# A change to a kernel

A Trainium2 kernel in raw Bass. Each change is traced through the code before it is run; then its result is given, and at the end why.

## The inputs

From the reference program:

~~~python
kernel_name = 'mk_lm_tower_d4_tok_ids1024_r4_d367ae'
~~~

The reference program's inputs, by name, type and shape:

~~~text
x: int32 [16, 128]
L0_tok_level_emb: float32 [32, 256]
L0_attn_query_mat: float32 [256, 16, 64]
L0_attn_key_mat: float32 [256, 16, 64]
L0_attn_value_mat: float32 [256, 16, 64]
L0_attn_linear_m1: float32 [1024, 256]
L0_ffn_qw: float32 [256, 256]
L0_ffn_qb: float32 [256]
L0_ffn_kw: float32 [256, 64]
L0_ffn_kb: float32 [64]
L0_ffn_vw: float32 [256, 64]
L0_ffn_vb: float32 [64]
L0_ffn_ow: float32 [256, 256]
L0_ffn_ob: float32 [256]
L0_ffn_gate_w: float32 [256, 8]
L0_ffn_w1: float32 [8, 256, 512]
L0_ffn_w2: float32 [8, 512, 256]
L0_ffn_norm1_w: float32 [256]
L0_ffn_norm2_w: float32 [256]
L1_attn_Wq: float32 [256, 256]
L1_attn_bq: float32 [256]
L1_attn_Wk: float32 [256, 256]
L1_attn_bk: float32 [256]
L1_attn_Wv: float32 [256, 256]
L1_attn_bv: float32 [256]
L1_attn_Wo: float32 [256, 256]
L1_attn_bo: float32 [256]
L1_attn_W1: float32 [256, 1024]
L1_attn_b1: float32 [1024]
L1_attn_W2: float32 [1024, 256]
L1_attn_b2: float32 [256]
L1_attn_g1: float32 [256]
L1_attn_beta1: float32 [256]
L1_attn_g2: float32 [256]
L1_attn_beta2: float32 [256]
L1_ffn_w1: float32 [1024, 256]
L1_ffn_conv_w: float32 [1024, 1, 3]
L1_ffn_conv_b: float32 [1024]
L1_ffn_w2: float32 [256, 1024]
L2_attn_q: float32 [256]
L2_attn_k: float32 [256]
L2_attn_log_decay: float32 [16]
L2_attn_norm_weight: float32 [256]
L2_attn_o_w: float32 [256, 256]
L2_ffn_gate_w: bfloat16 [32, 256]
L2_ffn_bias: float32 [32]
L2_ffn_W1: bfloat16 [32, 256, 128]
L2_ffn_W3: bfloat16 [32, 256, 128]
L2_ffn_W2: bfloat16 [32, 128, 256]
L2_ffn_sw1: bfloat16 [128, 256]
L2_ffn_sw3: bfloat16 [128, 256]
L2_ffn_sw2: bfloat16 [256, 128]
L3_attn_in_proj_w: float32 [256, 768]
L3_attn_in_proj_b: float32 [768]
L3_attn_short_w: float32 [256, 1, 3]
L3_attn_short_b: float32 [256]
L3_attn_fw1: float32 [1, 64]
L3_attn_fb1: float32 [64]
L3_attn_fw2: float32 [64, 128]
L3_attn_fb2: float32 [128]
L3_attn_fw3: float32 [128, 512]
L3_attn_fb3: float32 [512]
L3_attn_out_w: float32 [256, 256]
L3_attn_out_b: float32 [256]
L3_ffn_gate_w: float32 [256, 8]
L3_ffn_gate_b: float32 [8]
L3_ffn_expert_w: float32 [8, 256, 256]
L3_ffn_expert_b: float32 [8, 256]
~~~

## The kernel

This version passes the check below. Parts that the changes do not touch are left out, as marked.

~~~python
from contextlib import ExitStack
import numpy as np
import concourse.bass as bass
from concourse import mybir
from concourse.alu_op_type import AluOpType as ALU
ACT = mybir.ActivationFunctionType
F32 = mybir.dt.float32
BF16 = mybir.dt.bfloat16
F32R = mybir.dt.float32r
I32 = mybir.dt.int32
U32 = mybir.dt.uint32
AX_X = mybir.AxisListType.X
B, S, D = 16, 128, 256
P = 128
TILES = B
KT = D // P
LANES = 2
HEADSTART = 16
CHUNK = 4
CHUNKS = TILES // CHUNK
# ... lines 21 to 37 left out
def shape_constants():
# ... lines 39 to 55 left out
    im0 = im.copy()
    im0[:, 0] = 0.0
    nyquist = np.cos(np.pi * i)
    packed = im.copy()
    packed[:, 0] = nyquist
    re1 = re.copy()
# ... lines 62 to 74 left out
SIGNALS = [
    "biased", "blocks", "branch", "clipped", "combined", "converted", "counts", "den", "diag",
    "expert_done", "first_tap", "hidden", "hidden_ps", "high", "highest", "k_apart", "kept",
    "last_T", "last_rows", "last_turned", "level", "logits", "low", "masked", "middle_tap",
    "moments", "moments_b", "moments_c", "normed", "o", "oT", "oT_ps", "onehot", "ones_set", "out",
# ... lines 80 to 82 left out
    "shifted_var_c", "silu", "squares", "stats", "stats_b", "stats_c", "stored", "taps", "top",
    "top_ps", "turned", "unit", "unit_ps", "v1", "weighed", "x", "x2", "xT", "x_bo", "xn", "y_ps",
]
class Signal:
    def __init__(self, sem):
        self.sem, self.base = sem, HEADSTART
    def nth(self, n):
        return n + (self.base + 1)
    def before(self, n):
        return n + (self.base + 1 - LANES)
    def advance(self, n):
        self.base += n
class Loads:
    def __init__(self, sem):
        self.sem, self.count = sem, 0
    def more(self, n=1):
        self.count += n
    def all(self):
        return 16 * self.count
def scratch(nc, ctx, phase):
    def sb(name, shape, dt=F32):
        return ctx.enter_context(nc.sbuf_tensor(f"{phase}_{name}", shape, dt))
    def ps(name, shape, dt=F32):
        return ctx.enter_context(nc.psum_tensor(f"{phase}_{name}", shape, dt))
# ... lines 107 to 113 stand in the diff
                if valid(u - lag):
# ... lines 115 to 122 stand in the diff
    for o, x in zip(out, blocks):
        last = nc.tensor.transpose(o, x, ident[0:x.shape[0], 0:x.shape[0]])
    return last
def level_tables(nc, k):
    with ExitStack() as ctx:
        sb, ps = scratch(nc, ctx, "level_tables")
        tok = sb("tok", [B, S], I32)
        tokf = sb("tokf", [B, S])
        opens, closes = sb("opens", [B, S]), sb("closes", [B, S])
        depth, low, high = sb("depth", [B, S]), sb("low", [B, S]), sb("high", [B, S])
        level = sb("level", [B, S])
        emb = sb("emb", [LEVELS, D])
        stats, mom = sb("stats0", [LEVELS, 6]), sb("mom0", [LEVELS, 2])
        rstd = sb("rstd0", [LEVELS, 1])
        xn = sb("xn0", [LEVELS, D])
        xnT = sb("xnT0", [P, KT, LEVELS])
        qT = sb("qT0", [P, 8, LEVELS])
        k_pairs = sb("k_pairs", [P, 8, 2 * LEVELS])
        v_quads = sb("v_quads", [P, 4, 2, P])
        turned = ps("turned0", [P, 512])
        q_ps, k_ps, v_ps = (ps(n, [P, 8, LEVELS]) for n in ("q_ps", "k_ps", "v_ps"))
        s_ps = ps("s_ps", [LEVELS, 512])
        m_ps = ps("m_ps", [P, 4, D])
        wq, wk, wv, m1 = (k.region_a[:, n * 2048:(n + 1) * 2048] for n in range(4))
# ... lines 147 to 149 left out
        C, sig = k.const, k.sig
        with nc.Block() as block:
# ... lines 152 to 164 left out
            def _(dve):
                link = k.chain(dve)
                dve.wait_ge(k.load_small.sem, k.load_small.all())
# ... lines 168 to 210 left out
            def _(pe):
                pe.wait_ge(k.load_small.sem, k.load_small.all())
# ... lines 213 to 219 left out
                pe.wait_ge(k.load_a.sem, k.load_a.all())
# ... lines 221 to 239 left out
            def _(act):
                act.wait_ge(sig("turned").sem, sig("turned").nth(0))
                nc.scalar.copy(xnT[:], turned[:, 0:KT * LEVELS].rearrange("p (t l) -> p t l", t=KT)
# ... lines 243 to 246 left out
                nc.scalar.copy(k.score_rows[:], s_ps[:])
        for name in ("moments", "level", "shifted_var", "rstd", "xn", "turned", "xT", "proj", "blocks", "qk", "scores", "out"):
            sig(name).advance(1)
def rsqrt(nc, pool, k, out, in_, scale, eps, t):
    nc.gpsimd.tensor_scalar(out, in_, scale, eps, ALU.mult, ALU.add).then_inc(k.sig("shifted_var").sem, 1)
    pool.wait_ge(k.sig("shifted_var").sem, k.sig("shifted_var").nth(t))
    return nc.gpsimd.tensor_tensor(out, out, spread(k.minus_half[0:out.shape[0], 0:1], out.shape), ALU.pow)
def level_attention(nc, k):
    DEPTH = 2 * LANES
    with ExitStack() as ctx:
        sb, ps = scratch(nc, ctx, "level_attention")
# ... lines 258 to 267 left out
        C, sig = k.const, k.sig
        all_levels = lambda ap: spread(ap.unsqueeze(2), [P, HEADS, LEVELS])
        all_heads = lambda ap: spread(ap.unsqueeze(1), [P, HEADS, LEVELS])
        def run(eng, ops):
            def of_tile(op):
                return lambda i, v: op(v % DEPTH, i * DEPTH + v)
            pipelined(eng, TILES // DEPTH, DEPTH, 0, [(lag, of_tile(op)) for lag, op in ops])
        with nc.Block() as block:
# ... lines 276 to 345 left out
            def _(act):
                def keep_levels(r, t):
                    act.wait_ge(sig("turned").sem, sig("turned").nth(t))
                    nc.scalar.copy(onehotT[:, r, :], small_ps[r][0:LEVELS, 0:P]).then_inc(sig("xT").sem, 1)
# ... lines 350 to 352 left out
                def keep_weights(r, t):
                    act.wait_ge(sig("pT_ps").sem, sig("pT_ps").nth(t))
                    nc.scalar.copy(wT[:, r], turn_ps[r % LANES][:]).then_inc(sig("pT").sem, 1)
                def store_rows(r, t):
                    act.wait_ge(sig("out").sem, sig("out").nth(t))
                    nc.scalar.copy(k.h[:, t, :], small_ps[r][:, 256:512]).then_inc(sig("stored").sem, 1)
# ... lines 359 to 365 left out
        for name in ("onehot", "turned", "xT", "counts", "scores", "masked", "top", "shifted", "probs",
                     "weighed", "den", "recip", "normed", "pT_ps", "pT", "out", "stored"):
            sig(name).advance(TILES)
# ... lines 369 to 385 left out
def load_gqa(k, sp):
# ... lines 387 to 394 left out
    for to, source in pairs:
        sp.dma_start(to, source).then_inc(k.load_b.sem, 16)
    k.load_b.more(len(pairs))
def load_mha(k, sp):
# ... lines 399 to 408 left out
    for to, source in pairs:
        sp.dma_start(to, source, allow_slow_non_contiguous=True).then_inc(k.load_a.sem, 16)
    k.load_a.more(len(pairs))
def repeat_heads(nc, k):
    w = attention_weights(k.region_b)
    r4 = lambda ap: ap.rearrange("p (g r d) -> p g r d", g=4, r=4)
    with nc.Block() as block:
        @block.gpsimd
        def _(pool):
            pool.wait_ge(k.load_b.sem, k.load_b.all())
            for to, raw in ((w["wqk"][:, 0, D:], w["k_raw"][:, 0, :]), (w["wqk"][:, 1, D:], w["k_raw"][:, 1, :]),
                            (w["wv"][:, 0, :], w["v_raw"][:, 0, :]), (w["wv"][:, 1, :], w["v_raw"][:, 1, :]),
                            (w["bqk"][:, D:], w["kb_raw"]), (w["bv"], w["vb_raw"])):
                n = raw.shape[0]
                nc.gpsimd.tensor_copy(r4(to), spread(raw.rearrange("p (g d) -> p g d", g=4).unsqueeze(2),
# ... lines 424 to 428 left out
def self_attention(nc, k, rope):
# ... lines 430 to 432 left out
    with ExitStack() as ctx:
        sb, ps = scratch(nc, ctx, ("mha" if rope else "gqa"))
# ... lines 435 to 463 left out
        C, sig = k.const, k.sig
# ... lines 465 to 467 left out
        def run(eng, ops):
            def of_tile(op):
                return lambda i, v: op(v % LANES, v % DEPTH, i * DEPTH + v)
            pipelined(eng, TILES // DEPTH, DEPTH, 0, [(lag, of_tile(op)) for lag, op in ops])
        with nc.Block() as block:
            @block.vector
            def _(dve):
# ... lines 475 to 507 left out
                def rotate(n, r, t):
# ... lines 509 to 514 left out
                    nc.vector.tensor_tensor(qk[:, n], qk_raw[:, n], spread(C("cos").unsqueeze(1), [P, 2, D]),
                                            ALU.mult).then_inc(sig("rotated").sem, 1)
                def keys_apart(n, r, t):
                    dve.wait_ge(sig("qT").sem, sig("qT").nth(t))
                    for f in range(KT):
                        last = nc.vector.tensor_tensor(
                            k_apart[:, n, f],
                            spread(a_ps[n][:, P * (KT + f):P * (KT + f + 1)].unsqueeze(1), [P, GROUP, P]),
                            spread(C("headmask").unsqueeze(2), [P, GROUP, P]), ALU.mult)
# ... lines 524 to 527 left out
                def shift(n, r, t):
                    dve.wait_ge(sig("top").sem, sig("top").nth(t))
                    nc.vector.tensor_tensor(e[:, n], score_ps[:], spread(top[:, n].unsqueeze(2), [P, HEADS, P]),
                                            ALU.subtract).then_inc(sig("shifted").sem, 1)
                def sum_exponents(n, r, t):
# ... lines 533 to 537 left out
                    nc.vector.tensor_copy(by_head(share[:, n]), spread(den[:, n].unsqueeze(2), [P, HEADS, HD])
# ... lines 539 to 559 left out
                dve.wait_ge(loads.sem, loads.all())
# ... lines 561 to 570 left out
            def _(pool):
                def inverse_root(source, shifted, done, out, variance, eps):
                    def op(n, r, t):
                        pool.wait_ge(sig(source).sem, sig(source).nth(t))
# ... lines 575 to 596 left out
                pool.wait_ge(loads.sem, loads.all())
# ... lines 598 to 607 left out
            def _(pe):
# ... lines 609 to 686 left out
                pe.wait_ge(loads.sem, loads.all())
# ... lines 688 to 692 left out
            def _(act):
                def keep_xT(n, r, t):
# ... lines 695 to 700 left out
                    else:
                        nc.scalar.copy(xT[:, n], turn(a_ps[n])).then_inc(sig("xT").sem, 1)
# ... lines 703 to 705 left out
                def keep_probs(q):
                    def op(n, r, t):
                        act.wait_ge(sig("pT_ps").sem, sig("pT_ps").nth(t * 4 + q))
                        bank = (a_ps, b_ps)[q % 2][n]
                        nc.scalar.copy(eT[:, n, 4 * q:4 * q + 4, :], bank[:].rearrange("p (m q) -> p m q", m=4)
                                       ).then_inc(sig("pT").sem, 1)
                    return op
                def keep_qT(n, r, t):
                    act.wait_ge(sig("qkT_ps").sem, sig("qkT_ps").nth(t))
                    nc.scalar.copy(qT[:, n], turn(a_ps[n])).then_inc(sig("qT").sem, 1)
                def keep_share(n, r, t):
                    act.wait_ge(sig("share_ps").sem, sig("share_ps").nth(t))
                    nc.scalar.copy(share_T[:, n], turn(b_ps[n])).then_inc(sig("share_T").sem, 1)
# ... lines 719 to 722 left out
                def keep_last(n, r, t):
# ... lines 724 to 730 left out
                    else:
                        nc.scalar.copy(last_T[:, n], turn(b_ps[n])).then_inc(sig("last_T").sem, 1)
                def keep_logits(n, r, t):
                    act.wait_ge(sig("logits").sem, sig("logits").nth(t))
                    nc.scalar.copy(k.xT[:, :, bass.ds(t * P, P)], last_T[:, n])
                    nc.scalar.copy(k.logits[:, t, 0:8], b_ps[n][:, 0:8]).then_inc(sig("stored").sem, 1)
                act.wait_ge(loads.sem, loads.all())
                ops = [(2, exponents), (2, keep_probs(0)), (2, keep_probs(1)), (1, keep_qT),
                       (2, keep_probs(2)), (2, keep_probs(3)), (2, keep_share)]
                run(act, ops + ([(0, keep_xT), (2, keep_last)] if rope else
# ... lines 741 to 746 left out
        for name in names:
            sig(name).advance(TILES)
        for name in ("pT_ps", "pT"):
            sig(name).advance(4 * TILES)
def route(nc, k, experts, chosen, capacity, biased):
    with ExitStack() as ctx:
        sb, ps = scratch(nc, ctx, f"route{experts}")
# ... lines 754 to 761 left out
        C, sig = k.const, k.sig
        gates = k.gates[:, :, 0:experts]
        flat = lambda x: x[:].rearrange("p t e -> p (t e)")
        with nc.Block() as block:
# ... lines 766 to 775 left out
            def _(dve):
# ... lines 777 to 781 left out
                if biased:
                    dve.wait_ge(k.load_small.sem, k.load_small.all())
                    link(nc.vector.tensor_tensor(choice[:], probs[:], spread(bias[:].unsqueeze(1), shape), ALU.add))
# ... lines 785 to 793 left out
                iota = spread(C("iota")[:, 0:experts].unsqueeze(1), shape)
                for j in range(chosen):
                    to = hit if j else picked
                    link(nc.vector.tensor_tensor(to[:], iota, spread(indexf[:, :, j:j + 1], shape), ALU.is_equal))
# ... lines 798 to 810 left out
                link(nc.vector.tensor_tensor(hit[:], hit[:], spread(total[:].unsqueeze(2), shape), ALU.mult))
# ... lines 812 to 816 left out
                nc.tensor.matmul(flat(rank_ps), C("before"), flat(picked), start=True, stop=False)
                nc.tensor.matmul(flat(rank_ps), C("ones"), flat(earlier), start=False,
                                 stop=True).then_inc(sig("ranks").sem, 1)
        for name in ("probs", "picked", "ranks"):
            sig(name).advance(1)
def experts(nc, k, count, w1, w2, gated, target, hidden_bias, prefetch):
    F = 4
    WIDE = CHUNK * P
    with ExitStack() as ctx:
        sb, ps = scratch(nc, ctx, f"experts{count}")
# ... lines 827 to 829 left out
        y_ps = [ps(f"y_ps{n}", [P, CHUNK, D]) for n in range(2)]
        sig = k.sig
        rounds = count // LANES
        unit_order = [(n, c) for n in range(LANES) for c in range(CHUNKS)]
        PER = len(unit_order)
        with nc.Block() as block:
# ... lines 836 to 840 left out
            def _(sp):
                prefetch(k, sp)
                with sp.Fori(0, rounds) as i:
                    for n in range(LANES):
                        e = i * LANES + n
                        sp.wait_ge(sig("expert_done").sem, sig("expert_done").before(e))
                        sp.dma_start(w1_sb[:, n], w1[:, e]).then_inc(k.load_lane[n].sem, 16)
                        sp.dma_start(w2_sb[:, n], w2[:, e]).then_inc(k.load_lane[n].sem, 16)
            @block.tensor
            def _(pe):
                with pe.Fori(0, rounds) as i:
                    def first(n, c, u):
                        if c == 0:
                            pe.wait_ge(k.load_lane[n].sem, i * 32 + (k.load_lane[n].all() + 32))
                        for f in range(F):
                            pe.wait_ge(sig("hidden").sem, i * (F * PER) + (sig("hidden").nth(F * u + f) - F))
# ... lines 857 to 861 left out
                    def second(n, c, u):
                        pe.wait_ge(sig("hidden").sem, i * (F * PER) + sig("hidden").nth(F * u + F - 1))
                        pe.wait_ge(sig("combined").sem, i * PER + sig("combined").before(u))
                        for j in range(CHUNK):
                            for f in range(F):
                                last = nc.tensor.matmul(y_ps[u % 2][:, j], hid[u % 2][:, f, P * j:P * (j + 1)],
                                                        w2_sb[:, n, f, :], start=(f == 0), stop=(f == F - 1))
                        last.then_inc(sig("y_ps").sem, 1)
# ... lines 870 to 873 left out
                    second(*unit_order[-1], PER - 1)
            @block.scalar
            def _(act):
                with act.Fori(0, rounds) as i:
                    for u, (n, c) in enumerate(unit_order):
                        act.wait_ge(sig("y_ps").sem, i * PER + sig("y_ps").before(u))
                        for f in range(F):
                            act.wait_ge(sig("hidden_ps").sem, i * (F * PER) + sig("hidden_ps").nth(F * u + f))
                            if hidden_bias is None:
# ... lines 883 to 889 left out
            def _(dve):
                with dve.Fori(0, rounds) as i:
                    for u, (n, c) in enumerate(unit_order):
                        dve.wait_ge(sig("y_ps").sem, i * PER + sig("y_ps").nth(u))
                        dve.wait_ge(sig("combined").sem, i * PER + (sig("combined").nth(u) - 1))
                        for j in range(CHUNK):
                            t = CHUNK * c + j
                            if gated:
                                last = nc.vector.scalar_tensor_tensor(
                                    target[:, t], y_ps[u % 2][:, j], k.gates[:, t, bass.ds(i * LANES + n, 1)],
                                    target[:, t], ALU.mult, ALU.add)
                            else:
                                last = nc.vector.tensor_tensor(target[:, t], y_ps[u % 2][:, j], target[:, t],
                                                               ALU.add)
                        last.then_inc(sig("combined").sem, 1)
                        if c == CHUNKS - 1:
                            dve.sem_inc(sig("expert_done").sem, 1)
        for n in range(LANES):
            k.load_lane[n].more(2 * rounds)
        units = rounds * PER
        for name, n in (("hidden", F * units), ("hidden_ps", F * units), ("y_ps", units), ("combined", units),
                        ("expert_done", count)):
            sig(name).advance(n)
def close_gqa(nc, k):
    with ExitStack() as ctx:
        sb, ps = scratch(nc, ctx, "close_gqa")
# ... lines 916 to 918 left out
        sig = k.sig
        with nc.Block() as block:
# ... lines 921 to 933 left out
            def _(pool):
                pool.wait_ge(sig("squares").sem, sig("squares").nth(TILES - 1))
                nc.gpsimd.tensor_tensor(rstd[:], mean[:], spread(k.eps_rms[:], [P, TILES]),
                                        ALU.add).then_inc(sig("shifted_var").sem, 1)
                pool.wait_ge(sig("shifted_var").sem, sig("shifted_var").nth(0))
                nc.gpsimd.tensor_tensor(rstd[:], rstd[:], spread(k.minus_half[:], [P, TILES]),
                                        ALU.pow).then_inc(sig("rstd").sem, 1)
                with pool.Fori(0, TILES // LANES) as i:
# ... lines 942 to 947 left out
            def _(dve):
                dve.wait_ge(k.load_small.sem, k.load_small.all())
                dve.wait_ge(sig("rstd").sem, sig("rstd").nth(0))
                with dve.Fori(0, TILES // LANES) as i:
# ... lines 952 to 956 left out
        for name, n in (("squares", TILES), ("shifted_var", 1), ("rstd", 1), ("xn", TILES), ("kept", TILES)):
            sig(name).advance(n)
STOP = 8
def norm_pieces(ctx, nc, phase):
    sb, _ = scratch(nc, ctx, phase)
# ... lines 962 to 964 left out
    sig = k.sig
# ... lines 966 to 975 left out
    sig = k.sig
# ... lines 977 to 987 left out
    sig = k.sig
# ... lines 989 to 994 left out
def by_lanes(eng):
    return eng.Fori(0, TILES // LANES)
def lanes_of(i):
    return [(n, i * LANES + n) for n in range(LANES)]
def load_bitlinear(k, sp):
    w1 = k.region_b[:, 0:2048].rearrange("p (t n) -> p t n", n=D)
    w2 = k.region_b[:, 2048:4096].rearrange("p (t n) -> p t n", n=1024)
    for to, source in ((w1, by_rows(k.dram["L1_ffn_w1"])), (w2, by_rows(k.dram["L1_ffn_w2"])),
                       (k.conv_w[:], k.dram["L1_ffn_conv_w"].rearrange("(t p) a j -> p t (a j)", p=P)),
                       (k.conv_b[:], as_columns(k.dram["L1_ffn_conv_b"]))):
        sp.dma_start(to, source, allow_slow_non_contiguous=True).then_inc(k.load_b.sem, 16)
    k.load_b.more(4)
def load_decay(k, sp):
# ... lines 1008 to 1017 left out
    for to, source in pairs:
        sp.dma_start(to, source).then_inc(k.load_a.sem, 16)
    k.load_a.more(len(pairs))
def bitlinear(nc, k):
    CT = 8
    WIDE = CHUNK * P
    with ExitStack() as ctx:
        sb, ps = scratch(nc, ctx, "bitlinear")
# ... lines 1026 to 1032 left out
        C, sig = k.const, k.sig
        with ExitStack() as ctx2, nc.Block() as block:
# ... lines 1035 to 1042 left out
            def _(dve):
                link = k.chain(dve)
                nc.vector.tensor_copy(k.ident16[:], C("ident"))
                dve.wait_ge(k.load_b.sem, k.load_b.all())
# ... lines 1047 to 1073 left out
            def _(act):
                act.wait_ge(sig("turned").sem, sig("turned").nth(0))
                for half in range(2):
                    nc.scalar.copy(w1T[:, half].rearrange("p (c n) -> p c n", c=CT), turned[half][:])
                    nc.scalar.copy(w2T[:, :, P * half:P * (half + 1)], turned[2 + half][:])
# ... lines 1079 to 1081 left out
        for name in ("stats", "moments", "x", "turned"):
            sig(name).advance(1)
        with ExitStack() as ctx2, nc.Block() as block:
# ... lines 1085 to 1140 left out
            def _(act):
                with by_lanes(act) as i:
                    for n, t in lanes_of(i):
                        act.wait_ge(sig("unit_ps").sem, sig("unit_ps").nth(t))
                        nc.scalar.copy(unit_bc[:, bass.ds(t * P, P)], bc_ps[n][:])
                    for n, t in lanes_of(i):
                        act.wait_ge(sig("turned").sem, sig("turned").nth(t))
                        nc.scalar.copy(qT[:, :, bass.ds(t * P, P)], q_ps[n][:]).then_inc(sig("stored").sem, 1)
        for name in NORM_SIGNALS + ["top", "clipped", "recip", "diag", "scaled", "shifted", "rounded", "unit_ps",
                                    "turned", "stored"]:
            sig(name).advance(TILES)
        with ExitStack() as ctx2, nc.Block() as block:
# ... lines 1153 to 1163 left out
            y_ps = ps2("y_ps", [P, CHUNK, D])
            by_seq = lambda x: x.rearrange("p (b s) -> p b s", b=CHUNK)
            def run(eng, ops):
                def of_chunk(op):
                    return lambda i, v: op(v % 2, i * 2 + v)
                pipelined(eng, CHUNKS // 2, 2, 0, [(lag, of_chunk(op)) for lag, op in ops])
            @block.tensor
            def _(pe):
# ... lines 1172 to 1190 left out
                def output(n, c):
                    pe.wait_ge(sig("stored").sem, sig("stored").nth(c) - 1)
                    pe.wait_ge(sig("rounded").sem, sig("rounded").nth(c))
                    for j in range(CHUNK):
                        for m in range(CT):
                            last = nc.tensor.matmul(y_ps[:, j], q[:, m, P * j:P * (j + 1)], w2T[:, m, :],
                                                    start=(m == 0), stop=(m == CT - 1))
                    last.then_inc(sig("y_ps").sem, 1)
# ... lines 1199 to 1202 left out
            def _(act):
# ... lines 1204 to 1210 left out
                def silu(m):
# ... lines 1212 to 1216 left out
                def keep_scale(n, c):
                    act.wait_ge(sig("unit_ps").sem, sig("unit_ps").nth(c))
                    nc.scalar.copy(scale_bc[:], scale_ps[:]).then_inc(sig("recip").sem, 1)
                ops = []
                for m in range(CT):
                    ops += [(0, middle_tap(m))] + ([(0, silu(m - 1))] if m else []) + ([(1, keep_scale)] if m == 4 else [])
                run(act, ops + [(0, silu(CT - 1))])
            @block.gpsimd
            def _(pool):
                def scale(n, c):
                    pool.wait_ge(sig("recip").sem, sig("recip").nth(c))
                    nc.gpsimd.tensor_tensor(act_h[n][:], act_h[n][:], spread(scale_bc[:].unsqueeze(1), [P, CT, WIDE]),
# ... lines 1229 to 1231 left out
            def _(dve):
# ... lines 1233 to 1257 left out
                def units(n, c):
# ... lines 1259 to 1267 left out
                    nc.vector.tensor_tensor(diag[:], spread(C("ident").unsqueeze(1), [P, CHUNK, P]),
                                            spread(inv[:].unsqueeze(2), [P, CHUNK, P]), ALU.mult
# ... lines 1270 to 1277 left out
                def add_output(n, c):
                    dve.wait_ge(sig("y_ps").sem, sig("y_ps").nth(c))
                    for j in range(CHUNK):
                        t = c * CHUNK + j
                        last = nc.vector.scalar_tensor_tensor(k.h[:, t, :], y_ps[:, j], f[:, j:j + 1], k.h[:, t, :],
# ... lines 1283 to 1293 left out
        for name in ("padded", "hidden_ps", "middle_tap", "first_tap", "taps", "hidden"):
            sig(name).advance(CHUNKS * CT)
        for name in ("highest", "top_ps", "top", "clipped", "unit", "diag", "unit_ps", "recip", "scaled", "shifted",
                     "rounded", "y_ps", "stored"):
            sig(name).advance(CHUNKS)
def decay_attention(nc, k):
# ... lines 1300 to 1303 left out
    C, sig = k.const, k.sig
    with ExitStack() as ctx:
        sb, ps = scratch(nc, ctx, "decay")
# ... lines 1307 to 1313 left out
        with nc.Block() as block:
            @block.vector
            def _(dve):
                link = k.chain(dve)
                dve.wait_ge(k.load_a.sem, k.load_a.all())
# ... lines 1319 to 1338 left out
            def _(act):
# ... lines 1340 to 1344 left out
                nc.scalar.copy(o_wT[:], turned[:])
# ... lines 1346 to 1350 left out
            def _(pe):
                pe.wait_ge(k.load_a.sem, k.load_a.all())
# ... lines 1353 to 1357 left out
        for name in ("top", "unit", "recip", "probs", "turned"):
            sig(name).advance(1)
        sig("powers").advance(HEADS)
        for name in NORM_SIGNALS:
            sig(name).advance(TILES)
        with nc.Block() as block:
# ... lines 1364 to 1371 left out
            def _(act):
                for h in range(HEADS):
                    act.wait_ge(sig("out").sem, sig("out").nth(h))
                    nc.scalar.copy(all_out[:, :, HD * h:HD * (h + 1)], out_ps[h % 4][:]
                                   ).then_inc(sig("stored").sem, 1)
        sig("out").advance(HEADS)
        sig("stored").advance(HEADS)
        with ExitStack() as ctx2, nc.Block() as block:
# ... lines 1380 to 1385 left out
            def _(act):
                with by_lanes(act) as i:
# ... lines 1388 to 1391 left out
                    for n, t in lanes_of(i):
                        act.wait_ge(sig("turned").sem, sig("turned").nth(t))
                        nc.scalar.copy(normedT[:, n], bank[n][:]).then_inc(sig("xT").sem, 1)
# ... lines 1395 to 1429 left out
        for name in ("squares", "xT", "shifted_var", "rstd", "xn", "kept", "turned", "out"):
            sig(name).advance(TILES)
def load_hyena(k, sp):
# ... lines 1433 to 1445 left out
    for to, source in pairs:
        sp.dma_start(to, source, allow_slow_non_contiguous=True).then_inc(k.load_b.sem, 16)
# ... lines 1448 to 1457 left out
def load_mixture(k, sp):
# ... lines 1459 to 1465 left out
    for to, source in pairs:
        sp.dma_start(to, source).then_inc(k.load_a.sem, 16)
    k.load_a.more(len(pairs))
def swiglu_gates(nc, k, shared, x_high, x_low):
# ... lines 1470 to 1472 left out
    C, sig = k.const, k.sig
    with ExitStack() as ctx:
        sb, ps = scratch(nc, ctx, "swiglu_gates")
# ... lines 1476 to 1480 left out
        with nc.Block() as block:
# ... lines 1482 to 1495 left out
            def _(pe):
                pe.wait_ge(k.load_a.sem, k.load_a.all())
# ... lines 1498 to 1517 left out
            def _(act):
                act.wait_ge(sig("proj").sem, sig("proj").nth(0))
                nc.scalar.copy(gate_wT[:], raw_ps[:, 0:2, 0:32])
                nc.scalar.copy(shared.rearrange("p (m n) -> p m n", n=P), raw_ps[:, 2:8])
                with by_lanes(act) as i:
                    for n, t in lanes_of(i):
                        act.wait_ge(sig("turned").sem, sig("turned").nth(t))
                        act.wait_ge(sig("low").sem, sig("low").before(t))
                        nc.scalar.copy(x_high[:, :, bass.ds(t * P, P)], bank[n][:])
                        nc.scalar.copy(xT[:, n], bank[n][:]).then_inc(sig("xT").sem, 1)
                    for n, t in lanes_of(i):
                        act.wait_ge(sig("logits").sem, sig("logits").nth(t))
                        nc.scalar.copy(k.logits[:, t, :], bank[n][:, 0, 0:32]).then_inc(sig("stored").sem, 1)
        sig("proj").advance(1)
        for name in NORM_SIGNALS + ["turned", "xT", "low", "logits", "stored"]:
            sig(name).advance(TILES)
def swiglu_experts(nc, k, x_high, x_low, shared):
    E, I = 32, 128
    WIDE = CHUNK * P
    W = 2 * KT * I + D
    d = k.dram
    w1 = d["L2_ffn_W1"].rearrange("e (t p) i -> p e t i", p=P)
    w3 = d["L2_ffn_W3"].rearrange("e (t p) i -> p e t i", p=P)
    w2 = d["L2_ffn_W2"].rearrange("e p n -> p e n")
    rounds = E // LANES
    PER = LANES * CHUNKS
    HIDS = 4
    sig = k.sig
    def item(signal, i, v, back=0):
        return i * PER + (signal.nth(v) - back)
# ... lines 1548 to 1554 stand in the diff
        high = [sb(f"high{n}", [P, WIDE], F32R) for n in range(HIDS)]
        low = [sb(f"low{n}", [P, WIDE], F32R) for n in range(HIDS)]
        a_ps = [ps(f"a_ps{n}", [P, WIDE]) for n in range(2)]
        b_ps = [ps(f"b_ps{n}", [P, WIDE]) for n in range(2)]
        y_ps = [ps(f"y_ps{n}", [P, CHUNK, D]) for n in range(2)]
        def weights(v):
            one = w[:, v // CHUNKS % LANES]
            return (one[:, 0:KT * I].rearrange("p (t i) -> p t i", t=KT),
                    one[:, KT * I:2 * KT * I].rearrange("p (t i) -> p t i", t=KT), one[:, 2 * KT * I:])
        with nc.Block() as block:
            @block.sync
            def _(sp):
                load_hyena(k, sp)
                with sp.Fori(0, rounds) as i:
                    for n in range(LANES):
                        e = i * LANES + n
                        sp.wait_ge(sig("converted").sem, sig("converted").before(e))
                        for source, at in ((w1, 0), (w3, KT * I)):
                            sp.dma_start(raw[:, n, at:at + KT * I].rearrange("p (t i) -> p t i", t=KT),
                                         source[:, e]).then_inc(k.load_lane[n].sem, 16)
# ... lines 1575 to 1614 stand in the diff
                    c = v % CHUNKS
                    if c == 0:
                        pe.wait_ge(sig("converted").sem, i * LANES + sig("converted").nth(v // CHUNKS))
                    w1, w3, _ = weights(v)
                    pe.wait_ge(sig("hidden").sem, item(sig("hidden"), i, v, 2))
                    for bank, part in ((a_ps, w1), (b_ps, w3)):
                        for x in (x_high, x_low):
                            for t in range(KT):
                                last = nc.tensor.matmul(bank[v % 2][:], part[:, t, :],
                                                        x[:, t, c * WIDE:(c + 1) * WIDE],
                                                        start=(x is x_high and t == 0),
                                                        stop=(x is x_low and t == KT - 1))
                    last.then_inc(sig("hidden_ps").sem, 1)
                def second(i, v):
                    pe.wait_ge(sig("low").sem, item(sig("low"), i, v))
                    pe.wait_ge(sig("combined").sem, item(sig("combined"), i, v, 2))
                    for j in range(CHUNK):
                        for part in (high, low):
                            last = nc.tensor.matmul(y_ps[v % 2][:, j], part[v % HIDS][:, P * j:P * (j + 1)],
                                                    weights(v)[2], start=(part is high), stop=(part is low))
                    last.then_inc(sig("y_ps").sem, 1)
                pipelined(pe, rounds, PER, CHUNKS, [(0, first), (2, second)])
            @block.scalar
            def _(act):
                def silu(i, v):
                    act.wait_ge(sig("hidden").sem, item(sig("hidden"), i, v, 2))
                    act.wait_ge(sig("hidden_ps").sem, item(sig("hidden_ps"), i, v))
                    nc.scalar.activation(gate_h[v % 2][:], a_ps[v % 2][:], ACT.Silu).then_inc(sig("silu").sem, 1)
                def high_part(i, v):
# ... lines 1644 to 1650 stand in the diff
                    dve.wait_ge(sig("silu").sem, item(sig("silu"), i, v))
                    dve.wait_ge(sig("low").sem, item(sig("low"), i, v, HIDS))
                    nc.vector.tensor_tensor(hid[v % HIDS][:], gate_h[v % 2][:], b_ps[v % 2][:], ALU.mult
                                            ).then_inc(sig("hidden").sem, 1)
                def combine(i, v):
                    dve.wait_ge(sig("y_ps").sem, item(sig("y_ps"), i, v))
                    dve.wait_ge(sig("combined").sem, item(sig("combined"), i, v, 1))
                    for j in range(CHUNK):
                        t = CHUNK * (v % CHUNKS) + j
                        e = i * LANES + v // CHUNKS
                        column = bass.ds(e, 1)
                        last = nc.vector.scalar_tensor_tensor(k.h[:, t], y_ps[v % 2][:, j], k.gates[:, t, column],
                                                              k.h[:, t], ALU.mult, ALU.add)
                    last.then_inc(sig("combined").sem, 1)
                pipelined(dve, rounds, PER, CHUNKS, [(0, product), (3, combine)])
        for n in range(LANES):
            k.load_lane[n].more(3 * rounds)
        total = rounds * PER + CHUNKS
# ... lines 1669 to 1675 stand in the diff
    with ExitStack() as ctx:
        sb, ps = scratch(nc, ctx, "hyena")
        pieces = norm_pieces(ctx, nc, "hyena")
        w_taps = sb("w_taps", [P, 3, KT, D])
        w_branch = sb("w_branch", [P, KT, D])
        f1, f2 = sb("filter1", [64, P]), sb("filter2", [P, P])
        coefs = sb("coefs", [P, D])
        H13, H22 = sb("H13", [P, 2, D]), sb("H22", [P, 2, D])
        x = sb("x", [P, LANES, D])
        padded = sb("padded", [P, LANES, KT, S + 2])
        v, branch = sb("v", [P, LANES, D]), sb("branch", [P, LANES, D])
        y1, y2 = sb("y1", [P, LANES, 2, D]), sb("y2", [P, LANES, 2, D])
        z, zT = sb("z", [P, LANES, D]), sb("zT", [P, LANES, KT, P])
        a_ps, b_ps, c_ps, x_ps = ([ps(f"{c}_ps{n}", [P, 512]) for n in range(LANES)] for c in "abcx")
        in_proj = w["in_proj"].rearrange("p t (c i) -> p t c i", i=3)
        taps = w["short_w"].rearrange("p (c j) -> p c j", j=3)
        with nc.Block() as block:
            @block.vector
            def _(dve):
                dve.wait_ge(k.load_b.sem, k.load_b.all())
                nc.vector.memset(padded[:], 0.0)
                bias = w["in_bias"][0:3].rearrange("p (c i) -> p c i", i=3)
                nc.vector.tensor_tensor(k.v_bias[0:3, :], bias[:, :, 0], w["taps_T"], ALU.mult)
# ... lines 1699 to 1708 left out
            def _(pe):
                pe.wait_ge(k.load_b.sem, k.load_b.all())
# ... lines 1711 to 1725 left out
            def _(act):
                act.wait_ge(k.load_b.sem, k.load_b.all())
# ... lines 1728 to 1732 left out
                nc.scalar.copy(coefs[:], a_ps[0][:, 0:D]).then_inc(sig("hidden").sem, 1)
# ... lines 1734 to 1736 left out
        sig("out").advance(1)
        sig("hidden").advance(3)
        sig("hidden_ps").advance(3)
        def run(eng, ops):
            def of_tile(op):
                return lambda i, v: op(v % LANES, i * LANES + v)
            pipelined(eng, TILES // LANES, LANES, 0, [(lag, of_tile(op)) for lag, op in ops])
        with nc.Block() as block:
# ... lines 1745 to 1827 left out
            def _(act):
                halves = lambda bank: bank[:, 0:D].rearrange("p (t n) -> p t n", t=KT)
                def keep_xT(n, t):
                    act.wait_ge(sig("turned").sem, sig("turned").nth(t))
                    nc.scalar.copy(padded[:, n, :, 1:S + 1], halves(x_ps[n])).then_inc(sig("xT").sem, 1)
                def keep_v(n, t):
                    act.wait_ge(sig("proj").sem, sig("proj").nth(t))
                    nc.scalar.copy(v[:, n], a_ps[n][:, 0:D]).then_inc(sig("v1").sem, 1)
                def keep_zT(n, t):
                    act.wait_ge(sig("oT_ps").sem, sig("oT_ps").nth(t))
                    nc.scalar.copy(zT[:, n], halves(b_ps[n])).then_inc(sig("oT").sem, 1)
                run(act, [(1, keep_xT), (1, keep_v), (2, keep_zT)])
        for name in NORM_SIGNALS + ["scores", "rotated", "pv", "o", "out", "kept", "qk", "turned", "xT", "proj", "v1",
                                    "branch", "oT_ps", "oT"]:
            sig(name).advance(TILES)
def mixture(nc, k):
    E = 8
# ... lines 1845 to 1848 left out
    C, sig = k.const, k.sig
    with ExitStack() as ctx:
        sb, ps = scratch(nc, ctx, "mixture")
# ... lines 1852 to 1860 left out
        def run(eng, ops):
            def of_tile(op):
                return lambda i, v: op(v % LANES, i * LANES + v)
            pipelined(eng, TILES // LANES, LANES, 0, [(lag, of_tile(op)) for lag, op in ops])
        with nc.Block() as block:
            @block.vector
            def _(dve):
# ... lines 1868 to 1907 left out
                def combine(q):
                    def op(n, t):
                        for e in (2 * q, 2 * q + 1):
                            if e % 2 == 0:
                                dve.wait_ge(sig("y_ps").sem, sig("y_ps").nth(t * (E // 2) + q))
# ... lines 1913 to 1921 left out
                nc.vector.memset(bias_rows[:], 0.0).then_inc(sig("ones_set").sem, 1)
                dve.wait_ge(sig("ones_set").sem, sig("ones_set").nth(0))
                dve.wait_ge(k.load_a.sem, k.load_a.all())
# ... lines 1925 to 1932 left out
            def _(pe):
# ... lines 1934 to 1945 left out
                def products(q):
                    def op(n, t):
# ... lines 1948 to 1951 left out
                        last.then_inc(sig("y_ps").sem, 1)
# ... lines 1953 to 1962 left out
                pe.wait_ge(k.load_a.sem, k.load_a.all())
# ... lines 1964 to 1966 left out
            def _(act):
                def keep_xT(n, t):
                    act.wait_ge(sig("turned").sem, sig("turned").nth(t))
                    nc.scalar.copy(xT[:, n], a_ps[n][:]).then_inc(sig("xT").sem, 1)
# ... lines 1971 to 1973 left out
                def keep_shares(n, t):
                    act.wait_ge(sig("share_ps").sem, sig("share_ps").nth(t))
                    nc.scalar.copy(shareT[:, n], bias_ps[n][:, 0, 0:P]).then_inc(sig("share_T").sem, 1)
                run(act, [(1, keep_xT), (2, keep_shares), (1, exponents)])
        for name in NORM_SIGNALS + ["logits", "xn", "top", "shifted", "probs", "den", "recip", "normed", "picked",
                                    "clipped", "unit", "rounded", "weighed", "turned", "xT", "share_ps", "share_T",
                                    "out", "kept"]:
            sig(name).advance(TILES)
        sig("combined").advance(TILES * E)
        sig("y_ps").advance(TILES * E // 2)
        sig("ones_set").advance(1)
class Context:
    pass
def tower(nc, dram, out):
    k = Context()
    k.dram = dram
    with ExitStack() as ctx:
        sb = lambda name, shape, dt=F32: ctx.enter_context(nc.sbuf_tensor(name, shape, dt))
# ... lines 1992 to 2002 left out
        k.shared = sb("shared", [P, 6 * P])
# ... lines 2004 to 2011 left out
        def sig(name):
            if name not in signals:
                signals[name] = Signal(ctx.enter_context(nc.semaphore("s_" + name)))
            return signals[name]
        k.sig = sig
        k.load_small, k.load_a, k.load_b, k.store = (
            Loads(ctx.enter_context(nc.semaphore(name))) for name in ("load_small", "load_a", "load_b", "store"))
# ... lines 2019 to 2027 left out
        k.load_lane = [Loads(ctx.enter_context(nc.semaphore(f"load_lane{n}"))) for n in range(LANES)]
# ... lines 2029 to 2053 left out
        if STOP > 5:
            with ExitStack() as layer:
                parts = [layer.enter_context(nc.sbuf_tensor(name, [P, KT, TILES * S], F32R)) for name in
                         ("x_high", "x_low")]
                swiglu_gates(nc, k, k.shared[:], *(x[:] for x in parts))
                route(nc, k, 32, 4, 2 * 2 * 512 * 4 // 32, biased=True)
                swiglu_experts(nc, k, *(x[:] for x in parts), k.shared[:])
# ... lines 2061 to 2065 left out
def store(nc, k, out):
    with nc.Block() as block:
        @block.sync
        def _(sp):
            sp.dma_start(out.rearrange("b s d -> s b d"), k.h[:]).then_inc(k.store.sem, 16)
            k.store.more()
            for loads in (k.load_a, k.load_b, k.load_small, *k.load_lane):
                if loads.count:
                    sp.wait_ge(loads.sem, loads.all())
            sp.wait_ge(k.store.sem, k.store.all())
# ... lines 2076 to 2102 left out
~~~

## The check

Each version is built for the chip and then run in the instruction-level simulator with its race detector on. The run must end, and the outputs must be finite and agree with the reference within bounds. A version can fail by a data race, a semaphore race, a deadlock, NaN or inf, wrong values, a read of memory that it has not written, or a refusal by the build. The simulator fills memory that was never written with NaN and refuses most reads of bytes that still belong to an earlier tile.

## Change 1, to the kernel above

~~~diff
--- before.py
+++ after.py
@@ -107,7 +107,7 @@
     return sb, ps
 def spread(ap, shape):
     return ap.broadcast_to(shape)
-def pipelined(eng, rounds, per, tail, ops):
+def pipelined(eng, rounds, per, tail, ops, last_apart=False):
     def issue(i, units, valid):
         for u in units:
             for lag, op in ops:
@@ -115,8 +115,10 @@
                     op(i, u - lag)
     longest = max(lag for lag, _ in ops)
     issue(0, range(per), lambda v: v >= 0)
-    with eng.Fori(1, rounds) as i:
+    with eng.Fori(1, rounds - last_apart) as i:
         issue(i, range(per), lambda v: True)
+    if last_apart:
+        issue(rounds - 1, range(per), lambda v: True)
     issue(rounds, range(tail + longest), lambda v: v < tail)
 def transposes(nc, out, blocks, ident):
     last = None
@@ -1548,7 +1550,6 @@
     with ExitStack() as ctx:
         sb, ps = scratch(nc, ctx, "swiglu")
         raw = sb("raw", [P, LANES, W], BF16)
-        zero = sb("zero", [P, 1], BF16)
         w = sb("w", [P, LANES, W], F32R)
         gate_h = [sb(f"gate{n}", [P, WIDE]) for n in range(2)]
         hid = [sb(f"hidden{n}", [P, WIDE]) for n in range(HIDS)]
@@ -1575,40 +1576,12 @@
                         sp.dma_start(raw[:, n, 2 * KT * I:], w2[:, e]).then_inc(k.load_lane[n].sem, 16)
             @block.gpsimd
             def _(pool):
-                nc.gpsimd.memset(zero[:], 0.0).then_inc(sig("ones_set").sem, 1)
-                pool.wait_ge(sig("ones_set").sem, sig("ones_set").nth(0))
-                def convert(n, source):
-                    nc.gpsimd.tensor_tensor(w[:, n], source, spread(zero[:], [P, W]), ALU.add
-                                            ).then_inc(sig("converted").sem, 1)
-                def next_expert(i, v):
-                    if v % CHUNKS == 1:
-                        n = (v // CHUNKS + 1) % LANES
-                        pool.wait_ge(sig("y_ps").sem, item(sig("y_ps"), i, v, 2))
-                        if n:
-                            pool.wait_ge(k.load_lane[n].sem, i * 48 + (k.load_lane[n].all() + 48))
-                            convert(n, raw[:, n])
-                        elif i is last_round:
-                            convert(0, shared)
-                        else:
-                            pool.wait_ge(k.load_lane[0].sem, i * 48 + (k.load_lane[0].all() + 96))
-                            convert(0, raw[:, 0])
                 def low_part(i, v):
                     pool.wait_ge(sig("high").sem, item(sig("high"), i, v))
                     pool.wait_ge(sig("y_ps").sem, item(sig("y_ps"), i, v, HIDS))
                     nc.gpsimd.tensor_tensor(low[v % HIDS][:], hid[v % HIDS][:], high[v % HIDS][:].bitcast(F32),
                                             ALU.subtract).then_inc(sig("low").sem, 1)
-                last_round = rounds - 1
-                pool.wait_ge(k.load_lane[0].sem, k.load_lane[0].all() + 48)
-                convert(0, raw[:, 0])
-                with pool.Fori(0, last_round) as i:
-                    for v in range(PER):
-                        low_part(i, v)
-                        next_expert(i, v)
-                for v in range(PER):
-                    low_part(last_round, v)
-                    next_expert(last_round, v)
-                for v in range(CHUNKS):
-                    low_part(rounds, v)
+                pipelined(pool, rounds, PER, CHUNKS, [(0, low_part)])
             @block.tensor
             def _(pe):
                 def first(i, v):
@@ -1644,7 +1617,21 @@
                     act.wait_ge(sig("hidden").sem, item(sig("hidden"), i, v))
                     act.wait_ge(sig("y_ps").sem, item(sig("y_ps"), i, v, HIDS))
                     nc.scalar.copy(high[v % HIDS][:], hid[v % HIDS][:]).then_inc(sig("high").sem, 1)
-                pipelined(act, rounds, PER, CHUNKS, [(0, silu), (1, high_part)])
+                def convert(n, source):
+                    nc.scalar.copy(w[:, n], source).then_inc(sig("converted").sem, 1)
+                def next_expert(i, v):
+                    in_round = i if isinstance(i, int) else 1
+                    if v % CHUNKS == 1 and in_round < rounds:
+                        n = (v // CHUNKS + 1) % LANES
+                        shared_next = n == 0 and in_round == rounds - 1
+                        act.wait_ge(sig("y_ps").sem, item(sig("y_ps"), i, v, 2))
+                        if not shared_next:
+                            loaded = k.load_lane[n].all() + (48 if n else 96)
+                            act.wait_ge(k.load_lane[n].sem, i * 48 + loaded)
+                        convert(n, shared if shared_next else raw[:, n])
+                act.wait_ge(k.load_lane[0].sem, k.load_lane[0].all() + 48)
+                convert(0, raw[:, 0])
+                pipelined(act, rounds, PER, CHUNKS, [(0, silu), (1, high_part), (1, next_expert)], last_apart=True)
             @block.vector
             def _(dve):
                 def product(i, v):
@@ -1669,7 +1656,6 @@
         for name in ("hidden", "hidden_ps", "silu", "high", "low", "y_ps", "combined"):
             sig(name).advance(total)
         sig("converted").advance(E + 1)
-        sig("ones_set").advance(1)
 def hyena(nc, k):
     w = hyena_weights(k)
     C, sig = k.const, k.sig
~~~

### Trace

1. The hunks, in order.
 - `pipelined` signature: new argument `last_apart=False`.
 - `pipelined` body: the loop becomes `Fori(1, rounds - last_apart)`, followed by an unrolled `issue(rounds - 1, ...)` when the flag is set.
 - `swiglu_experts` scratch: `zero` [P, 1] BF16 is removed.
 - gpsimd block: the memset on `ones_set`, `convert`, `next_expert` and the hand-written loops go. `low_part` runs through `pipelined`.
 - scalar block: `convert` and `next_expert` arrive. They touch `w`, `raw`, `shared` and the semaphores `converted`, `y_ps`, `load_lane`. The first conversion is placed before the pipeline.
 - tail: `sig("ones_set").advance(1)` is removed.

2. Other callers of `pipelined`. With the default, `rounds - False` is the integer `rounds` and the new `if` is skipped, so they issue what they issued before. Here rounds = 32 // 2 = 16, PER = 2 * 4 = 8, CHUNKS = 4. For the scalar engine: round 0 unrolled with i = 0, a loop over i = 1..14, round 15 unrolled with i = 15, and a tail with i = 16 over u = 0..4. Each round appears once.

3. Pool order. `pipelined(pool, rounds, PER, CHUNKS, [(0, low_part)])` gives longest = 0: units 0..7 with i = 0, rounds 1..15 in the loop, and i = 16 with u = 0..3. That is 128 + 4 = 132 `low` increments, and `total = rounds * PER + CHUNKS` is 132. The waits of `low_part` on `high` and `y_ps` are unchanged. The count agrees.

4. Which units convert? `next_expert` has lag 1, so it sees v = u - 1.
 - u = 0 in a loop round gives v = -1, and -1 % 4 = 3 in Python, so nothing is issued. In round 0 `v >= 0` excludes it anyway.
 - u = 2 gives v = 1 and n = (0 + 1) % 2 = 1. u = 6 gives v = 5 and n = (1 + 1) % 2 = 0.
 - Round 0: `in_round` = 0, so both convert from `raw`.
 - Loop rounds: the loop index is not an int, `in_round` = 1, and 1 is neither 15 nor at least 16, so both convert from `raw`.
 - Round 15: `in_round` = 15, v = 1 converts lane 1 from `raw`, and v = 5 has `shared_next` true.
 - Tail: v = 1 has `in_round` = 16, and `in_round < rounds` stops it.
 The total is 1 + 16 * 2 = 33 conversions, against `sig("converted").advance(E + 1)` = 33.

5. Does each conversion feed the expert that PE expects? PE waits for `i * LANES + sig("converted").nth(v // CHUNKS)`, that is, base + 2i + 1 at v = 0 and base + 2i + 2 at v = 4. The first conversion (expert 0) brings base + 1. Round 0 v = 1 brings base + 2 for expert 1, and v = 5 brings base + 3 for expert 2. In a middle round, i = 7, v = 1 brings base + 16 for expert 15, and PE at i = 7, v = 4 waits for base + 16. In the tail PE waits for base + 33, the shared conversion. `weights(v)` picks lane 0 for the tail, and the shared weights went to n = 0. The mapping holds.

6. Are the loaded bytes there? Each expert adds three DMAs, 48 per lane. Lane 0 initially waits for `all() + 48`, expert 0. Lane 1 in round i waits for `i * 48 + all() + 48`, its load number i + 1, expert 2i + 1. Lane 0 at v = 5 waits for `i * 48 + all() + 96`, load i + 2, expert 2i + 2. At i = 14 that is `all()` + 768, the lane's last load; at i = 15 no wait is made because the source is `shared`. Could a later DMA's partial increments fill a wait early? SP loads a lane again only after `converted.before(e)` = base + e - 1, when expert e - 2 has been converted. Each wait therefore names the full count of everything issued on that semaphore so far, which meets the Trainium skill's DMA rule that only the full count shows all data landed. The same wait protects `raw` from being overwritten while ACT reads it, since the increment sits on the copy.

7. Can ACT overwrite `w` while PE reads it? At v = 1 `item(sig("y_ps"), i, v, 2)` is 8i + base + 2 - 2 = base + 8i, so every unit of the preceding rounds has finished `second`. Lane 1 was last read by units 4..7 of round i - 1, and its `first` reads precede those in PE order. At v = 5 the value is base + 8i + 4: units 0..3 of this round, the readers of lane 0, are done. The Trainium skill's TensorE page says matmuls complete in program order, so the increment on the last one covers the earlier ones. The overwrite is ordered, including the shared conversion at i = 15.

8. Does the move put a cycle between ACT and PE?
 - At u = 2 ACT issues silu(2), high_part(1), then the conversion, which waits for `second(-1)`. PE issues first(1), second(-1), first(2). silu(2) already waits for `hidden_ps` of unit 2, which follows second(-1), so the new wait is met by then.
 - At u = 6 the wait is for second(3). PE issues first(5), second(3), first(6), and silu(6) waits for first(6). It is met too.
 - The other way, PE first(4) needs the conversion at ACT u = 2. That step needs silu(2), from first(2), and high_part(1), which waits for `hidden` of unit 1 and `y_ps` of unit -3. All come before first(4). PE's second(1), issued after first(3), needs low(1), and ACT issues high_part(1) before the conversion.
 - At the round boundary, first(0) of round i + 1 needs the conversion at ACT u = 6. That depends on first(6), second(3), high_part(5) and expert 2i + 2's load. SP can start that load once expert 2i is converted.
 No cycle closes.

9. At the start ACT waits for lane 0's first load, converts, then meets silu(0). PE's first(0) waits for that conversion and nothing earlier needs ACT. SP issues experts 0 and 1 against headstart values: `before(0)` = base - 1 and `before(1)` = base. The start is not stuck.

10. Legality of `nc.scalar.copy(w[:, n], source)`. W = 2 * 2 * 128 + 256 = 768. `raw[:, n]` is [P, 768] BF16, and `shared` is `k.shared[:]`, [P, 6 * 128] = [P, 768] F32. The output is F32R in SBUF, as in `high_part`, whose ACT copy from F32 feeds the same matmuls. BF16 values survive widening, so the values stay those of the former add of zero. The Trainium skill's ScalarE page lists a plain copy as work of this engine and accepts bf16 or fp32 operands. `shared` was written by ACT in `swiglu_gates`, in an earlier Block and under that name.

11. `ones_set`. Its memset increment, its wait and its advance leave together. The later visible user, `mixture`, increments once, waits for `nth(0)` and advances by one; base and real value both stand one lower, so they agree. `zero` has no remaining reader in the printed lines.

12. Neighbours on ACT. `convert` writes only `w`, while `high_part` and `silu` write `high` and `gate_h`, so no same-engine dependence arises between `convert` and these two. In `swiglu_experts`, `converted` is incremented by a single engine, now ACT. The unrolled round 15 yields plain integers in `item`, as rounds 0 and 16 already do.

13. Weighing. No fault remains. The riskiest new access is ACT's write of `w[:, 0]` at v = 5, notably with `shared` in round 15; `act.wait_ge(sig("y_ps").sem, item(sig("y_ps"), i, v, 2))` closes it, and PE's issue order keeps that wait from blocking. The forecast is a pass, with small residual doubt about the builder's handling of the copy between dtypes.

Verdict before the run: it passes the check (chance of passing: 92 in 100).

### Result

The version passed the check.

## Why change 1 passed

A near version deadlocked:

~~~text
DeadlockException: Deadlock detected!
simulate(): machine quiescent with 6 timeline(s) still parked — deadlock:
  The program has branches, so an instruction said to be still to come may never run.
  Core 0: ACT is stuck at I-8177 (TensorCopy, kernel.py:1621): load_lane1 (Sem106) is 928 and must be >= 976. Everything found on this core that adds to it has run; SP I-7386 (DMACopy, kernel.py:1576) is the last in program order.
[cut]
~~~

From that version to this one:

~~~diff
--- before.py
+++ after.py
@@ -1621,7 +1621,8 @@
                     nc.scalar.copy(w[:, n], source).then_inc(sig("converted").sem, 1)
                 def next_expert(i, v):
-                    if v % CHUNKS == 1 and v // CHUNKS < LANES:
+                    in_round = i if isinstance(i, int) else 1
+                    if v % CHUNKS == 1 and in_round < rounds:
                         n = (v // CHUNKS + 1) % LANES
-                        shared_next = n == 0 and isinstance(i, int) and i == rounds - 1
+                        shared_next = n == 0 and in_round == rounds - 1
                         act.wait_ge(sig("y_ps").sem, item(sig("y_ps"), i, v, 2))
                         if not shared_next:
~~~

The place most easily broken is the tail. `issue(rounds, range(tail + longest), lambda v: v < tail)` also calls `next_expert`, with i = 16 and v from -1 to 3, and v = 1 passes `v % CHUNKS == 1`. By then all 33 conversions are issued: 1 + 16 * 2. `in_round = i if isinstance(i, int) else 1` with `in_round < rounds` tests 16 < 16 and stops it.

The near version used `v // CHUNKS < LANES`. v is at most 7, so the quotient is at most 1 and the guard never stops anything. In the tail n = 1, `shared_next` is false, and ACT waits on `load_lane[1]` for 16 * 48 + `all()` + 48. The message's 976 fixes `all()` at 160; the lane's 16 rounds of three DMAs end at 160 + 768 = 928, the printed value. No seventeenth load exists, and the message says that everything found on this core that adds to the semaphore has run. The rule comes from the code and the message: a wait must not exceed what its producers bring.

Round 15 is kept apart, so its i is the integer 15 and the `shared` conversion replaces a load that never comes.

On a chip. No chip run of this version is shown, and a pass in the simulator leaves that open.

The trace in hindsight. The forecast was right. Step 4 decided it: its tail bullet quotes `in_round < rounds` as what stops v = 1 at i = 16, the very call that deadlocked in the near version. Steps 6 and 7 close the load counts and the overwrite of `w`. The last step ranks the `w[:, 0]` write as riskiest, although the near version's run points to the tail guard. The result settles, for the simulator, the doubt about the copy between dtypes. Step 9 needs semaphores that really start at the headstart, and that set-up is left out.

To carry over. When work is moved into a pipelining helper that also issues a tail round, run each operation with the tail's index and check that its guard can be false there. Compare the largest semaphore value waited for with the total that the producer's loop brings.
